# A change to a kernel

A Trainium2 kernel in Tile. Each change is traced through the code before it is run; then its result is given, and at the end why.

## The inputs

From the reference program:

~~~python
kernel_name = 'mk_conv_preact_d4_conv_nchw16_f64d04'
~~~

The reference program's inputs, by name, type and shape:

~~~text
x: float32 [16, 16, 256, 256]
L0_conv_weight: float32 [16, 16, 3, 3]
L1_conv_filter_w: float32 [16, 16, 5]
L2_conv_ty: float32 [1, 256]
L2_conv_tx: float32 [1, 256]
L2_conv_weights_pole1: complex64 [16, 16, 4]
L2_conv_weights_pole2: complex64 [16, 16, 4]
L2_conv_weights_residue: complex64 [16, 16, 4, 4]
L3_conv_weight_int8: float32 [16, 16, 3, 3]
L3_conv_scale_weight: float32 [16]
L3_conv_bias: float32 [16]
~~~

## The kernel

This version passes the check below. Parts that the changes do not touch are left out, as marked.

~~~python
from contextlib import ExitStack
import numpy as np
import concourse.bass as bass
import concourse.tile as tile
from concourse import bass_isa, mybir
from concourse._compat import with_exitstack
F32 = mybir.dt.float32
BF16 = mybir.dt.bfloat16
AF = mybir.ActivationFunctionType
ALU = mybir.AluOpType
AX = mybir.AxisListType
PSUM = bass.MemoryType.PSUM
DRAM = bass.MemoryType.DRAM
P = 128
C = 16
S = 8
R = 32
RC = 8
N = 256
NX = 129
NP = 4
KP = C * NP
ROUND = 12582912.0
TWO_PI = float(np.float32(2.0 * np.pi))
BELOW_TWO_PI = 6.283185
# ... lines 26 to 31 left out
    def cos(a, b):
        return np.cos(2.0 * np.pi * (np.outer(a, b) % N) / N)
    def sin(a, b):
        return np.sin(2.0 * np.pi * (np.outer(a, b) % N) / N)
# ... lines 36 to 81 left out
    at, where, cols = 0, {}, []
# ... lines 83 to 90 left out
CONST, ROWS, WHERE = constants()
def bc(ap, axis, count):
    ap = ap.unsqueeze(axis)
    shape = list(ap.shape)
    shape[axis] = count
    return ap.to_broadcast(shape)
@with_exitstack
def layers(ctx, tc, x, w0, w1, w3, sw, bias, ty, tx, p1a, p1b, p1c, p2a, p2b, p2c, resa, resb,
           const, rows, out):
    nc = tc.nc
    B = x.shape[0]
    BK = B * C
    BG = 4
    dram = ctx.enter_context(tc.tile_pool(name="dram", bufs=1, space=DRAM))
    x2d = [dram.tile([C, N, N], F32, tag=f"x2d{b}", name=f"x2d{b}") for b in range(B)]
    x3d = [dram.tile([C, N, N], F32, tag=f"x3d{b}", name=f"x3d{b}") for b in range(B)]
    alphad = dram.tile([N, 2, 2, 8, B // BG, NX, BG], F32, tag="alphad", name="alphad")
    mixd = dram.tile([N // 2, 4, C, 2, 2, B, 32], F32, tag="mixd", name="mixd")
    keep = ctx.enter_context(tc.tile_pool(name="keep", bufs=1))
    small = ctx.enter_context(tc.tile_pool(name="small", bufs=4))
    def table(pool, name):
        at, n = WHERE[name]
        t = pool.tile([P, n], F32, tag=f"c_{name}", name=f"c_{name}")
        nc.sync.dma_start(t, const[:, at : at + n])
        return t
    def tt(eng, o, a, b, op):
        eng.tensor_tensor(o, a, b, op)
    V, Q = nc.vector, nc.gpsimd
    MUL, ADD, SUB = ALU.mult, ALU.add, ALU.subtract
    strip = table(keep, "strip").rearrange("p (m s) -> p m s", s=S)
    bc2 = keep.tile([P, B, 8, 2], F32, tag="bc2", name="bc2")
    so = keep.tile([P, 1], F32, tag="so", name="so")
    bi = keep.tile([P, 1], F32, tag="bi", name="bi")
    nc.sync.dma_start(so, sw)
    nc.sync.dma_start(bi, bias)
    def rsqrt(pool, dst, var, shape):
        s = pool.tile(shape, F32, tag="rs_s", name="rs_s")
        r = pool.tile(shape, F32, tag="rs_r", name="rs_r")
        nc.scalar.activation(s, var, AF.Sqrt)
        V.reciprocal(r, s)
        tt(V, r, r, var, MUL)
        tt(V, r, r, s, ADD)
        V.tensor_scalar(r, r, 0.5, None, MUL)
        V.reciprocal(dst, r)
    def strip_weights(pool, src, taps, dtype, name, parts):
        raw = pool.tile([P, taps, C], F32, tag=f"{name}r", name=f"{name}r")
        nc.sync.dma_start(raw, src)
        n = sum(c for _, _, c, _ in parts)
        w = pool.tile([P, n, P], dtype, tag=name, name=name)
        for to, frm, count, m in parts:
            for i in range(count):
                tt(Q, w[:, to + i, :].rearrange("p (o s) -> p o s", s=S), bc(raw[:, frm + i, :], 2, S),
                   bc(strip[:, m, :], 1, C), MUL)
        return w
    def taps3x3(w, flip):
        taps = []
        for dy in (0, -1, 1):
            for dx in (0, -1, 1):
                ky, kx = (1 - dy, 1 - dx) if flip else (1 + dy, 1 + dx)
                far = None if dy == 0 else w[:, (9 if dy < 0 else 12) + kx, :]
                taps.append((dy, dx, w[:, 3 * ky + kx, :], far))
        return taps
    def conv(psum, v, taps, done):
        for t in range(R // 2):
            ps = psum.tile([P, 2, N], F32, tag="ps_c", name="ps_c")
# ... lines 156 to 168 left out
    def by_strip(d):
        return d.rearrange("c (s r) w -> (c s) r w", s=S)
    SL = 32
    CH = 4
    SC = SL // CH
    W1 = 264
    U = N + 3
    def by_slot(d, r, s0, n):
        return d.rearrange("c (y s r) w -> (c y) s r w", y=2, r=4)[:, s0 : s0 + n, r, :]
    quads = [slice(32 * r, 32 * r + 32) for r in range(4)]
    halves = [slice(0, 64), slice(64, 128)]
    with ExitStack() as es:
        wp = es.enter_context(tc.tile_pool(name="a_w", bufs=1))
        xp = es.enter_context(tc.tile_pool(name="a_x", bufs=2 * CH))
        op = es.enter_context(tc.tile_pool(name="a_o", bufs=3))
        sp = es.enter_context(tc.tile_pool(name="a_s", bufs=2))
        cp = es.enter_context(tc.tile_pool(name="a_c", bufs=4))
        ps_0 = es.enter_context(tc.tile_pool(name="a_ps_0", bufs=3, space=PSUM))
        ps_1 = es.enter_context(tc.tile_pool(name="a_ps_1", bufs=2, space=PSUM))
        ps_s = es.enter_context(tc.tile_pool(name="a_ps_s", bufs=1, space=PSUM))
        group, first, ones = table(wp, "group4"), table(wp, "first"), table(wp, "ones")
        wt0 = wp.tile([P, 12, 64], F32, tag="wt0", name="wt0")
        nc.sync.dma_start(wt0, w0)
        wt1 = wp.tile([P, 6 * 64], F32, tag="wt1", name="wt1")
        nc.sync.dma_start(wt1, w1)
        va, vb = (wp.tile([P, SL, N + 2], F32, tag=k, name=k) for k in ("va", "vb"))
        v1 = wp.tile([P, (SL + 1) * W1 + 8], F32, tag="v1", name="v1")
# ... lines 196 to 198 left out
        def cell(n, name):
            return cp.tile([P, n], F32, tag=name, name=name)
        class Chain:
            def __init__(self):
                self.mv = cell(6, "mv")
                self.m3 = self.mv.rearrange("p (k m) -> p k m", m=2)
                Q.memset(self.mv, 0.0)
            def take(self, k, st, pads=None):
                mv = self.m3[:, k, :]
                V.bn_aggr(mv, st.rearrange("p a b -> p (a b)"))
                if pads is not None:
                    f = U / N
                    d, e = cell(1, "pd"), cell(1, "pe")
                    Q.tensor_scalar(d, mv[:, 0:1], pads, None, SUB)
                    tt(Q, e, d, d, MUL)
                    Q.tensor_scalar(mv[:, 0:1], d, f, pads, MUL, ADD)
                    Q.tensor_scalar(e, e, 1.0 - f, mv[:, 1:2], MUL, ADD)
                    Q.tensor_scalar(mv[:, 1:2], e, f, None, MUL)
            def means(self):
                ps = ps_s.tile([P, 16], F32, tag="ps_gn", name="ps_gn")
                nc.tensor.matmul(ps[:, 0:6], lhsT=group, rhs=self.mv, start=True, stop=True)
                gm = self.gm = cell(6, "gm")
                V.tensor_copy(gm, ps[:, 0:6])
                self.g3 = gm.rearrange("p (k m) -> p k m", m=2)
                self.d, self.nm = cell(3, "gd"), cell(3, "nm")
                tt(Q, self.d, self.m3[:, :, 0], self.g3[:, :, 0], SUB)
                tt(Q, self.d, self.d, self.d, MUL)
                Q.tensor_scalar(self.nm, self.g3[:, :, 0], -1.0, None, MUL)
            def spreads(self):
                ps = ps_s.tile([P, 16], F32, tag="ps_gn", name="ps_gn2")
                nc.tensor.matmul(ps[:, 0:3], lhsT=group, rhs=self.d, start=True, stop=True)
                self.var, self.s = cell(3, "gv"), cell(3, "sq")
                V.scalar_tensor_tensor(self.var, ps[:, 0:3], 1e-5, self.g3[:, :, 1], ADD, ADD)
                nc.scalar.activation(self.s, self.var, AF.Sqrt)
            def roots(self):
                r, self.rs, self.bias = cell(3, "rr"), cell(3, "rs"), cell(1, "bi")
                V.reciprocal(r, self.s)
                tt(V, r, r, self.var, MUL)
                tt(V, r, r, self.s, ADD)
                V.tensor_scalar(r, r, 0.5, None, MUL)
                V.reciprocal(self.rs, r)
                tt(V, self.bias, self.nm[:, 0:1], self.rs[:, 0:1], MUL)
            def select(self):
                rn = cell(2, "rn")
                Q.tensor_copy(rn[:, 0:1], self.rs[:, 2:3])
                Q.tensor_scalar(rn[:, 1:2], self.nm[:, 2:3], 2.0, None, MUL)
                self.sel = cp.tile([P, 8, 2], F32, tag="sel", name="sel")
                tt(Q, self.sel, bc(rn, 1, 8), bc(first, 2, 2), MUL)
            def to_all(self, b):
                ps = ps_s.tile([P, 16], F32, tag="ps_gn", name="ps_b")
                nc.tensor.matmul(ps, lhsT=ones, rhs=self.sel.rearrange("p a b -> p (a b)"), start=True, stop=True)
                V.tensor_copy(bc2[:, b, :, :].rearrange("p a b -> p (a b)"), ps)
        class Sample:
            pass
        def new_sample(b):
            o = Sample()
            o.b, o.xt, o.outs = b, [None] * CH, []
            o.st0, o.st1 = (sp.tile([P, SL // 2, 6], F32, tag=k, name=f"{k}_{b}") for k in ("st0", "st1"))
            return o
        def load(o, c):
            o.xt[c] = xp.tile([P, SC, N], F32, tag="xt", name=f"xt{o.b}_{c}")
            for r in range(4):
                nc.sync.dma_start(o.xt[c][quads[r]], by_slot(x[o.b], r, SC * c, SC))
        def see(o, c, part):
            for t in range(2 * part, 2 * part + 2):
                V.bn_stats(o.st0[:, SC // 2 * c + t, :], o.xt[c][:, 2 * t : 2 * t + 2, :].rearrange("p a b -> p (a b)"))
        def windows(o, g, c):
            def act(rows_, slots, src):
                scale, bias = g.rs[rows_, 0:1], g.bias[rows_]
                nc.scalar.activation(va[rows_, slots, 1 : 1 + N], src, AF.Identity, bias=bias, scale=scale)
                for to, frm in ((0, N - 1), (1 + N, 0)):
                    Q.tensor_scalar(va[rows_, slots, to : to + 1], src[:, :, frm : frm + 1], scale, bias, MUL, ADD)
# ... lines 271 to 275 left out
            yield
            n = SC if c + 1 < CH else SC - 1
            act(q3, slice(s0 + 1, s0 + 1 + n), o.xt[c][q3, 0:n, :])
            yield
            nc.sync.dma_start(vb[32:96, s0 : s0 + SC, :], va[32:96, s0 : s0 + SC, :])
            lo = max(s0, 1)
            for q_ in (quads[0], q3):
                nc.sync.dma_start(vb[q_, lo - 1 : s0 + SC - 1, :], va[q_, lo : s0 + SC, :])
                if c == 0:
                    nc.sync.dma_start(vb[q_, SL - 1 : SL, :], va[q_, 0:1, :])
            yield
        def layer0(o, t):
            ps = ps_0.tile([P, 2, N], F32, tag="ps_0", name="ps_0")
            for j in range(3):
                for h, (v, edge) in enumerate(((va, 0), (vb, SL - 1))):
# ... lines 291 to 293 left out
                    for k, (lo, hi, w) in enumerate(work):
                        nc.tensor.matmul(ps[halves[h], lo:hi, :], lhsT=wt0[:, w, :],
                                         rhs=v[:, 2 * t + lo : 2 * t + hi, j : j + N],
                                         start=j == 0 and k == 0, stop=j == 2 and hi == 2)
            k = 2 * t % SC
            xr = o.xt[2 * t // SC][:, k : k + 2, :]
            tt(V, xr, xr, ps, ADD)
            V.bn_stats(o.st1[:, t, :], xr.rearrange("p a b -> p (a b)"))
        def scaled(o, g):
            o.g = g
            o.w1 = sp.tile([P, 6 * 64], F32, tag="w1s", name="w1s")
            Q.tensor_scalar(o.w1, wt1, g.rs[:, 1:2], None, MUL)
            tt(Q, o.w1[:, 0:P], o.w1[:, 0:P], eye, ADD)
        def skewed(o, c, r, on_v=False):
            q_ = quads[r]
            to = v1s[q_, SC * c : SC * c + SC, 7 - r : 7 - r + N]
            if on_v:
                V.tensor_scalar(to, o.xt[c][q_], o.g.nm[q_, 1:2], None, ADD)
            else:
                nc.scalar.activation(to, o.xt[c][q_], AF.Identity, bias=o.g.nm[q_, 1:2])
            if c + 1 == CH and r == 3:
                Q.tensor_copy(v1s[0:64, SL, :], v1s[0:64, 0, :])
        def layer1(o, t):
            ps = ps_1.tile([P, 2, 512], F32, tag="ps_1", name="ps_1")
            for k in range(2):
                s = 2 * t + k
                before, after = (s - 1, 128) if s else (SL - 1, 192), (s + 1, 256 if s + 1 < SL else 320)
                for first_, pair in ((True, ((s, 4, 0), (s, 4, 64))),
                                     (False, ((before[0], 0, before[1]), (after[0], 8, after[1])))):
                    for h, (at, shift, w) in enumerate(pair):
                        lo = at * W1 + shift
                        nc.tensor.matmul(ps[halves[h], k, 0:U], lhsT=o.w1[:, w : w + 64], rhs=v1[:, lo : lo + U],
                                         start=first_, stop=not first_)
            k = 2 * t % SC
            if k == 0:
                o.outs.append(op.tile([P, SC, U], F32, tag="x2s", name="x2s"))
            to, mu = o.outs[-1][:, k : k + 2, :], o.g.g3[:, 1, 0:1]
            if t < T // 2 - 1:
                nc.scalar.activation(to, ps[:, :, 0:U], AF.Identity, bias=mu)
            else:
                V.tensor_scalar(to, ps[:, :, 0:U], mu, None, ADD)
        def leave(o, c):
            for r in range(4):
                q_ = quads[r]
                for lo, n in ((0, 3 - r), (U - r, r)):
                    if n:
                        Q.tensor_copy(o.outs[c][q_, :, lo : lo + n], bc(bc(o.g.g3[q_, 1, 0], 1, SC), 2, n))
            for r in range(4):
                Q.dma_start(by_slot(x2d[o.b], r, SC * c, SC), o.outs[c][quads[r], :, 3 - r : 3 - r + N])
            if c == 0:
                o.st2 = sp.tile([P, SL, 6], F32, tag="st2", name=f"st2_{o.b}")
        def leave_stats(o, slots):
            for s_ in slots:
                if s_ < SL:
                    V.bn_stats(o.st2[:, s_, :], o.outs[s_ // SC][:, s_ % SC, :])
        es.enter_context(tc.manual_schedule(engines={
            mybir.EngineType.PE, mybir.EngineType.DVE, mybir.EngineType.Activation, mybir.EngineType.Pool}))
        T = SL // 2
        LAG = 5
        def half0(b):
            past = samples[b - 1] if b else None
            older = samples[b - 2] if b > 1 else None
            nxt = new_sample(b + 1) if b + 1 < B else None
            samples.append(nxt)
            for t in range(T):
                layer0(samples[b], t)
                if past:
                    for k in range(4 * t // 3, min(4 * (t + 1) // 3, 16)):
                        skewed(past, k // 4, k % 4)
                if older and t < LAG:
                    leave_stats(older, range(2 * (T - LAG + t), 2 * (T - LAG + t) + 2))
                if nxt:
                    if t in (4, 7, 10, 13):
                        load(nxt, (t - 4) // 3)
                    if t > 7 and (t - 8) % 3 < 2:
                        see(nxt, (t - 8) // 3, (t - 8) % 3)
        def half1(b):
            o = samples[b] if b < B else None
            past = samples[b - 1] if b else None
            nxt = samples[b + 1] if b + 1 < B else None
            older = samples[b - 2] if b > 1 else None
            g = Chain()
            w = (step for c in range(CH) for step in windows(nxt, g, c)) if nxt else iter(())
            for t in range(T):
                if past:
# ... lines 379 to 383 left out
                if t == 0:
                    if o:
                        g.take(1, o.st1)
                    if older:
                        g.take(2, older.st2, older.g.g3[:, 1, 0:1])
                if nxt and 1 <= t < 3:
                    see(nxt, CH - 1, t - 1)
                if nxt and t == 3:
                    g.take(0, nxt.st0)
                if t == 4:
# ... lines 394 to 396 left out
                if t == 6:
                    g.roots()
                if t == 13 and o:
                    scaled(o, g)
                if t > 6:
                    next(w, None)
                    next(w, None)
                if older and t == 10:
                    g.select()
                if older and t == 12:
                    g.to_all(b - 2)
        samples = [new_sample(0)]
# ... lines 409 to 418 left out
        for c in range(CH):
            for _ in windows(samples[0], g, c):
                pass
        for b in range(B):
            half0(b)
# ... lines 424 to 437 left out
    late = ctx.enter_context(tc.tile_pool(name="late", bufs=1))
    gall = late.tile([P, B, P], F32, tag="gall", name="gall")
    def over_step(pool, t, name):
        d = pool.tile([P, 2], F32, tag=f"d_{name}", name=f"d_{name}")
        nc.sync.dma_start(d, t[:, 0:2].to_broadcast([P, 2]))
        r = pool.tile([P, 1], F32, tag=f"r_{name}", name=f"r_{name}")
        tt(V, r, d[:, 1:2], d[:, 0:1], SUB)
        V.tensor_scalar(r, r, float(N), None, MUL)
        V.reciprocal(r, r)
        return r
    FC = 8
    HC = 2
    new = lambda pool, shape, name: pool.tile([P, *shape], F32, tag=name, name=name)
    between = ExitStack()
    late2 = between.enter_context(tc.tile_pool(name="late2", bufs=1))
    t2 = new(late2, [HC, C, NX, 2], "t2")
    wy = new(late2, [N], "wy")
    pyr, pyi, py2 = (new(late2, [HC, C], k) for k in ("pyr", "pyi", "py2"))
    mod, alone, imag, real = (table(late2, k) for k in ("mod", "alone", "imag", "real"))
    blocks = [slice(k * P // 4, (k + 1) * P // 4) for k in range(4)]
    def sums_over_q(pool, psum):
        turn, turn_q = table(pool, "turn"), table(pool, "turn_q")
        vi = table(pool, "vi").rearrange("p (v i) -> p v i", v=2)
        wx = new(pool, [NX], "wx")
        for w, t, lo, n in ((wy, ty, 0, N), (wx, tx, 2 * N, NX)):
            rs = over_step(pool, t, f"c{lo}")
            for v in range(2):
                nc.sync.dma_start(w[64 * v : 64 * v + 64],
                                  rows[:, lo + v * n : lo + (v + 1) * n].to_broadcast([64, n]))
            V.tensor_scalar(w, w, rs, TWO_PI, MUL, MUL)
        pxr, pxi, px2 = (new(pool, [HC, C], k) for k in ("pxr", "pxi", "px2"))
        cf = new(pool, [HC * C, 4, NP], "cf")
        for k, at in enumerate(blocks):
            nc.sync.dma_start(pyr[at], p1c[0])
# ... lines 472 to 474 left out
        for v in range(2):
            nc.sync.dma_start(cf[64 * v : 64 * v + 64].rearrange("p n m q -> p (n m q)"), resb)
        yield
        for t, k in ((pyi, 0), (pxi, 0)):
            V.tensor_scalar(t, t, turn[:, k : k + 1], None, MUL)
# ... lines 480 to 482 left out
        V.tensor_scalar(pxr, pxr, turn[:, 3:4], None, MUL)
        tt(Q, cf, cf, bc(bc(turn_q, 1, HC * C), 3, NP), MUL)
        yield
        KQ = 4
        for h in range(HC):
            for k0 in range(0, C, KQ):
                e, g = new(pool, [KQ, NX], "qe"), new(pool, [KQ, NX], "qg")
                of = lambda c: bc(c[:, h, k0 : k0 + KQ], 2, NX)
                tt(Q, e, bc(wx, 1, KQ), of(pxi), SUB)
                nc.scalar.activation(g, e, AF.Square)
                tt(Q, g, g, of(px2), ADD)
                yield
                V.reciprocal(g, g)
                yield
                V.scalar_tensor_tensor(e, e, turn[:, 2:3], of(pxr), MUL, ADD)
                tt(V, e, e, g, MUL)
                w = new(pool, [2 * KQ, 2, 8, 8], "qw")
                c0 = h * C + k0
                for v in range(2):
                    tt(Q, w[:, :, v], bc(cf[:, c0 : c0 + KQ].rearrange("p n (m r) q -> p (n m) (r q)", m=2), 3, 8),
                       bc(bc(vi[:, v], 1, 8), 1, 2 * KQ), MUL)
                yield
                for k in range(KQ):
                    ps = psum.tile([P, 512], F32, tag="ps_a", name="ps_t")
                    for m in range(2):
                        nc.tensor.matmul(ps[:, m * NX : (m + 1) * NX], start=m == 0, stop=m == 1, rhs=e[:, k],
                                         lhsT=w[:, 2 * k + m].rearrange("p v r i -> p (v r i)"), skip_group_check=True)
                    nc.scalar.copy(t2[:, h, k0 + k].rearrange("p x r -> p r x"),
                                   ps[:, 0 : 2 * NX].rearrange("p (r x) -> p r x", r=2))
                    if k % 2:
                        yield
        a = new(pool, [HC, C], "qa")
        Q.tensor_copy(a, t2[:, :, :, 0, 0])
        Q.tensor_scalar(t2[:, :, :, 0, 0], t2[:, :, :, 0, 1], -1.0, None, MUL)
        Q.tensor_copy(t2[:, :, :, 0, 1], a)
        yield
    with ExitStack() as es:
        wp = es.enter_context(tc.tile_pool(name="b_w", bufs=1))
        ps_y = es.enter_context(tc.tile_pool(name="b_ps_y", bufs=3, space=PSUM))
        ps_a = es.enter_context(tc.tile_pool(name="b_ps_a", bufs=3, space=PSUM))
        ps_d = es.enter_context(tc.tile_pool(name="b_ps_d", bufs=2, space=PSUM))
# ... lines 524 to 526 left out
        hats = [wp.tile([P, 2, C, 2, KP], F32, tag=f"hat{m}", name=f"hat{m}") for m in range(2)]
        rt = wp.tile([P, C, 2, KP], F32, tag="rt", name="rt")
        xp = es.enter_context(tc.tile_pool(name="b_x", bufs=4))
        up = es.enter_context(tc.tile_pool(name="b_u", bufs=3))
        yp = es.enter_context(tc.tile_pool(name="b_y", bufs=3))
        ap_ = es.enter_context(tc.tile_pool(name="b_a", bufs=3))
        with ExitStack() as tmp:
            tp = tmp.enter_context(tc.tile_pool(name="b_t", bufs=1))
            full = table(tp, "full").rearrange("p (h m f) -> p h m f", m=2, h=2)
            nat, diag = table(tp, "nat"), table(tp, "diag")
            for m, (t, pole) in enumerate(((ty, p1b), (tx, p2b))):
                rs = over_step(tp, t, f"b{m}")
                w = tp.tile([P, 2], F32, tag=f"wn{m}", name=f"wn{m}")
                V.tensor_scalar(w, nat, rs, TWO_PI, MUL, MUL)
                pr, pi, h = (tp.tile([P, C * KP], F32, tag=k, name=f"{k}{m}") for k in ("pr", "pi", "h"))
                nc.sync.dma_start(pr, pole[0:1, :].to_broadcast([P, C * KP]))
                nc.sync.dma_start(pi, pole[1:2, :].to_broadcast([P, C * KP]))
                re, im, nre = (tp.tile([P, 2, C * KP], F32, tag=k, name=f"{k}{m}") for k in
                               ("re", "im", "nre"))
                nw = tp.tile([P, 2], F32, tag=f"nw{m}", name=f"nw{m}")
                V.tensor_scalar(nw, w, -1.0, None, MUL)
                tt(Q, h, pr, pr, MUL)
                for o in range(2):
                    e, g = (tp.tile([P, C * KP], F32, tag=f"{k}{o}", name=f"{k}{m}{o}") for k in ("e", "g"))
# ... lines 551 to 557 left out
                for o in range(2):
                    for i in range(0, C, 8):
                        cols = slice(i * KP, (i + 8) * KP)
                        for r, parts_ in enumerate(((re, im), (im, nre))):
                            ps = ps_y.tile([P, 8, KP], F32, tag="ps_y", name="ps_hat")
                            for k, v_ in enumerate(parts_):
                                nc.tensor.matmul(ps.rearrange("p i k -> p (i k)"), lhsT=full[:, o, k],
                                                 rhs=v_[:, o, cols], start=k == 0, stop=k == 1)
                            nc.scalar.copy(hats[m][:, o, i : i + 8, r, :], ps)
            res = tp.tile([P, 2, C, NP], F32, tag="res", name="res")
            for r in range(2):
                for h in range(2):
                    nc.sync.dma_start(res[h * KP : (h + 1) * KP, r], resa[r])
            for r in range(2):
                tt(V, rt[:, :, r, :].rearrange("p i (k q) -> p i k q", q=NP), bc(res[:, r], 2, C),
                   bc(bc(diag, 1, C), 3, NP), MUL)
        lp = es.enter_context(tc.tile_pool(name="b_l", bufs=2))
        cp = es.enter_context(tc.tile_pool(name="b_c", bufs=2 * BG))
        gp = es.enter_context(tc.tile_pool(name="b_g", bufs=2))
        qp = es.enter_context(tc.tile_pool(name="b_q", bufs=1))
        rows2 = alphad.rearrange("(p s) h r i q x b -> p s h r i q (x b)", s=2)
        es.enter_context(tc.manual_schedule(engines={mybir.EngineType.PE}))
        def quarters(b, g):
            xt = xp.tile([P, 2, 2, N], F32, tag="xt", name="xt")
            nc.sync.dma_start(xt, x2d[b].rearrange("c (h p) w -> p c h w", p=P)[:, 2 * g : 2 * g + 2])
            u = up.tile([P, 2, 2, N], F32, tag="u", name="u")
            V.scalar_tensor_tensor(u[:, 0], xt[:, :, 0, :], bc2[:, b, g, 1:2], xt[:, :, 1, :], ADD, ADD)
            tt(Q, u[:, 1], xt[:, :, 0, :], xt[:, :, 1, :], SUB)
            qd = up.tile([P, 2, 2, 2, P], F32, tag="qd", name="qd")
            for c, op_ in enumerate((ADD, SUB)):
                tt(V, qd[:, c], u[:, :, :, 0:P], u[:, :, :, P:N], op_)
            return qd
        def forth(b, i, v):
            y = yp.tile([P, 2, 3 * P], F32, tag="y", name="y")
            for c in range(2):
                ps = ps_y.tile([P, 512], F32, tag="ps_y", name="ps_y")
                to = ps[:, 0 : 2 * P].rearrange("p (r a f) -> p r a f", r=2, a=2)
                for a in range(2):
                    nc.tensor.matmul(to[:, :, a, :], lhsT=v[:, c, a, i % 2, :], start=a == 0, stop=a == 1,
                                     rhs=y1[:, a].rearrange("p (r f) -> p r f", r=2))
                for a in range(2):
                    nc.tensor.matmul(ps[:, 2 * P : 3 * P], lhsT=v[:, c, a, i % 2, :], start=False, stop=a == 1,
                                     rhs=hats[0][:, a, i].rearrange("p r k -> p (r k)"), skip_group_check=True)
                nc.scalar.activation(y[:, c, :], ps[:, 0 : 3 * P], AF.Copy, scale=bc2[:, b, i // 2, 0:1])
            return y
        def across(b, i, y, al, acc):
            sums = []
            for part, f in ((0, x1), (1, x2)):
                ps = ps_a.tile([P, 512], F32, tag="ps_a", name="ps_a")
                for c, (lo, hi) in enumerate(((0, 65), (65, NX))):
                    nc.tensor.matmul(ps[:, 0 : 2 * NX].rearrange("p (r x) -> p r x", r=2)[:, :, lo:hi],
                                     lhsT=y[:, c, part * P : (part + 1) * P], start=c == 0, stop=c == 1,
                                     rhs=f[:, 2 * lo : 2 * hi].rearrange("p (r x) -> p r x", r=2))
                sums.append(ps[:, 0 : 2 * NX])
            pc = ap_.tile([P, 2 * NX], F32, tag="pc", name="pc")
            nc.scalar.copy(pc, sums[0])
            flat = lambda t: t.rearrange("p r x -> p (r x)")
            V.scalar_tensor_tensor(flat(al[:, 0, :, :, b % BG]), sums[1], not0, pc, MUL, ADD)
# ... lines 616 to 620 left out
            ps = ps_d.tile([P, P], F32, tag="ps_d", name="ps_d")
            for c in range(2):
                nc.tensor.matmul(ps, lhsT=y[:, c, 2 * P :], start=c == 0, stop=c == 1,
                                 rhs=hats[1][:, c, i].rearrange("p r k -> p (r k)"))
            to = acc if i == 0 else gp.tile([P, 2, 2, KP], F32, tag="prod", name="prod")
            tt(V, to, bc(ps.rearrange("p (r k) -> p r k", r=2), 1, 2), bc(rt[:, i], 2, 2), MUL)
            if i:
                tt(Q, acc, acc, to, ADD)
        def project(b, acc):
            pt = gp.tile([P, 2, KP], F32, tag="pt", name="pt")
            qt = gp.tile([P, 2, KP], F32, tag="qt", name="qt")
            tt(V, pt[:, 0, :], acc[:, 0, 0, :], acc[:, 1, 1, :], SUB)
            tt(V, pt[:, 1, :], acc[:, 0, 1, :], acc[:, 1, 0, :], ADD)
            V.tensor_scalar(qt[:, 0, :], pt[:, 1, :], -1.0, None, MUL)
            V.tensor_copy(qt[:, 1, :], pt[:, 0, :])
            ps = ps_d.tile([P, P], F32, tag="ps_d", name="ps_g")
            for w, t in ((m1, pt), (m2, qt)):
                nc.tensor.matmul(ps, lhsT=w, rhs=t.rearrange("p r k -> p (r k)"), start=w is m1, stop=w is m2)
            V.tensor_copy(gall[:, b, :], ps)
        before, accs, due = None, [], []
        aside = sums_over_q(qp, ps_a)
        order = [(b0 + b, i) for b0 in range(0, B, BG) for i in range(0, C, 2) for b in range(BG)]
        for n, (b, i0) in enumerate(order):
            v = quarters(b, i0 // 2)
            if b % BG == 0:
                als = [lp.tile([P, 2, 2, NX, BG], F32, tag=f"al{k}", name=f"al{k}") for k in range(2)]
            if i0 == 0:
                accs.append(cp.tile([P, 2, 2, KP], F32, tag="acc", name="acc"))
            for k in range(2):
                y = forth(b, i0 + k, v)
                if due:
                    project(*due.pop())
                if before:
                    across(*before)
                    if before[1] == C - 1:
                        due.append((before[0], before[-1]))
                before = (b, i0 + k, y, als[k], accs[b])
            if n > 7 and n % 2:
                next(aside, None)
        across(*before)
        project(B - 1, before[-1])
        for _ in aside:
            pass
    with ExitStack() as es:
        ps_s = es.enter_context(tc.tile_pool(name="c_ps_s", bufs=2, space=PSUM))
        ps_m = es.enter_context(tc.tile_pool(name="c_ps_m", bufs=4, space=PSUM))
        zp = es.enter_context(tc.tile_pool(name="c_z", bufs=1))
        fp = es.enter_context(tc.tile_pool(name="c_f", bufs=2))
        lp = es.enter_context(tc.tile_pool(name="c_l", bufs=2))
        sp = es.enter_context(tc.tile_pool(name="c_s", bufs=2))
        gp = es.enter_context(tc.tile_pool(name="c_g", bufs=3))
        op = es.enter_context(tc.tile_pool(name="c_o", bufs=3))
        NF = N // 4
        FB = 4 * B // BG
        def poles(e8):
            af = afs[e8] = new(fp, [HC, 2, C, FC], "af")
            e, g = new(fp, [HC, C, FC], "ae"), new(fp, [HC, C, FC], "ag")
            for h in range(HC):
                tt(V, e[:, h], bc(wy[:, FC * e8 : FC * e8 + FC], 1, C), bc(pyi[:, h], 2, FC), SUB)
            yield
            tt(V, g, e, e, MUL)
            yield
            tt(V, g, g, bc(py2, 3, FC), ADD)
            yield
            V.reciprocal(g, g)
            yield
            for k, at in enumerate(blocks):
                tt(V, af[at, :, 1 - k % 2], e[at], g[at], MUL)
                yield
                tt(V, af[at, :, k % 2], g[at], bc(pyr, 3, FC)[at], MUL)
                yield
        KC = 8
        afs, lss, sks = {}, {}, {}
        def masked(n, k0):
            if n == NF:
                return
            ls = []
            for h in range(HC):
                l = new(lp, [KC, 4, 2, 8], f"l{h}")
                for r in range(2):
                    a = afs[n // 2][:, h, r, k0 : k0 + KC, n % 2 * 4 : n % 2 * 4 + 4]
                    tt(Q, l[:, :, :, r], bc(a, 3, 8), bc(bc(mod, 1, 4), 1, KC), MUL)
                ls.append(l.rearrange("p k f r i -> p k (f r i)"))
            lss[n, k0] = ls
        def system(n):
            sk = sks[n] = new(sp, [NX, 2 * C], "sk")
            for k0 in range(0, C, KC):
                masked(*((n, KC) if k0 == 0 else (n + 1, 0)))
                ls = lss.pop((n, k0))
                for k in range(k0, k0 + KC, 2):
                    ps = ps_s.tile([P, 2, 512], F32, tag="ps_s", name="ps_s")
                    for d in range(2):
                        for h in range(HC):
                            nc.tensor.matmul(ps[64 * h : 64 * h + 64, d, 0 : 2 * NX], lhsT=ls[h][:, k + d - k0],
                                             rhs=t2[:, h, k + d].rearrange("p x r -> p (x r)"), start=True, stop=True)
                        if d:
                            copy = V.tensor_copy if n == 0 and k % 4 else nc.scalar.copy
                            copy(sk[:, :, 2 * k : 2 * k + 4].rearrange("p x (k r) -> p x k r", r=2),
                                 ps[:, :, 0 : 2 * NX].rearrange("p k (x r) -> p x k r", r=2))
                        yield
        PX = 32
        GX = 8
        def load(n, h, f, to):
            rows_ = slice(64 * h + 16 * f, 64 * h + 16 * f + 16)
            nc.sync.dma_start(zs[n % 2][rows_, 4 * to : 4 * to + 4].rearrange("p q x b -> p (q x b)"),
                              alphad[4 * n + f, h].rearrange("r i q x b -> (r i) (q x b)"))
        def leave(n, p_):
            nc.sync.dma_start(mixd[2 * n + p_].rearrange("t k r u b g -> (t k r) (u b g)"),
                              obs[n][:, p_].rearrange("p u b g -> p (u b g)"))
        es.enter_context(tc.manual_schedule(engines={
            mybir.EngineType.PE, mybir.EngineType.DVE, mybir.EngineType.Activation, mybir.EngineType.Pool}))
        zs = [new(zp, [FB, NX, BG], f"z{k}") for k in range(2)]
        V.memset(zs[0], 0.0)
        Q.memset(zs[1], 0.0)
        for h in range(HC):
            for f in range(4):
                for to in ((0, 1) if f < 2 else (f,)):
                    load(0, h, f, to)
        for e8 in range(2):
            for _ in poles(e8):
                pass
        masked(0, 0)
        for to in range(2):
            block = zs[0][:, 4 * to : 4 * to + 4]
            V.tensor_scalar(block, block, alone[:, to : to + 1], None, MUL)
        for _ in system(0):
            pass
        def moves(n, at):
            if n and at in (2, 5):
                leave(n - 1, at // 3)
            if n == 1 and at == 0:
                Q.memset(zs[0][:, 0:8], 0.0)
            if n + 1 < NF and at % 3 == 1 and at < 24:
                part = at // 3
                h, f = part % 2, part // 2
                V.memset(zs[(n + 1) % 2][64 * h : 64 * h + 64, 4 * f, 0, 0:1], 0.0)
                load(n + 1, h, f, f)
        obs = {}
        coming = iter(())
        for n in range(NF):
            z, sk = zs[n % 2], sks.pop(n)
            steps = system(n + 1) if n + 1 < NF else iter(())
            ob = obs[n] = new(op, [2, 2, B, PX], "ob")
            def product(to, x_):
                nc.tensor.matmul(to, lhsT=sk[:, x_], rhs=z[:, :, x_], start=True, stop=True)
            for at in range(PX):
                if at % GX == 0:
                    ps = ps_m.tile([P, GX, 4 * B], F32, tag="ps_m", name="ps_m")
                if at == PX // 2 and n % 2 == 0 and n // 2 + 2 < NF // 2:
                    coming = poles(n // 2 + 2)
                moves(n, at)
                for a in range(4):
                    product(ps[32 * a : 32 * a + 32, at % GX], 1 + PX * a + at)
                if at % GX == GX - 1:
                    v = ps.rearrange("p g (n s b) -> p g n s b", n=2, s=2)
                    other = gp.tile([P, GX, 2, B], F32, tag="other", name="other")
                    nc.scalar.copy(other, v[:, :, :, 1])
                    for u, op_ in enumerate((ADD, SUB)):
                        tt(V, ob[:, :, u, :, at - GX + 1 : at + 1].rearrange("p n b g -> p g n b"), v[:, :, :, 0], other, op_)
                if at == GX:
                    first = slice(0, 32)
                    pe = ps_m.tile([P, GX, 4 * B], F32, tag="ps_m", name="ps_e")
                    product(pe[first, 0], 0)
                    alone_ = gp.tile([P, 2, 2, B], F32, tag="alone_", name="alone_")
                    V.tensor_copy(alone_[first], pe[first, 0].rearrange("p (n s b) -> p n s b", n=2, s=2))
                    for u, (op_, new_, old) in enumerate(((ADD, imag, real), (SUB, real, imag))):
                        e = gp.tile([P, 2, B], F32, tag=f"e{u}", name=f"e{u}")
                        to = ob[first, :, u, :, 0]
                        tt(Q, e[first], alone_[first, :, 0], alone_[first, :, 1], op_)
                        Q.tensor_scalar(e[first], e[first], new_[first], None, MUL)
                        Q.tensor_scalar(to, to, old[first], None, MUL)
                        tt(Q, to, to, e[first], ADD)
                if at % 2:
                    next(steps, None)
                if at % 4 == 2:
                    next(coming, None)
            for _ in steps:
                pass
        for p_ in range(2):
            leave(NF - 1, p_)
    between.close()
    last_ = ctx.enter_context(tc.tile_pool(name="last", bufs=1))
    mv3 = last_.tile([P, BK, 2], F32, tag="mv3", name="mv3")
    mx3 = last_.tile([P, BK], F32, tag="mx3", name="mx3")
    mn3 = last_.tile([P, BK], F32, tag="mn3", name="mn3")
    a3 = last_.tile([P, B], F32, tag="a3", name="a3")
    b3 = last_.tile([P, B], F32, tag="b3", name="b3")
    with ExitStack() as es:
        wp = es.enter_context(tc.tile_pool(name="d_w", bufs=1))
        ps_f = es.enter_context(tc.tile_pool(name="d_ps_f", bufs=2, space=PSUM))
        ps_z = es.enter_context(tc.tile_pool(name="d_ps_z", bufs=3, space=PSUM))
        ps_o = es.enter_context(tc.tile_pool(name="d_ps_o", bufs=3, space=PSUM))
# ... lines 813 to 815 left out
        exps = [wp.tile([P, C, 2, P], F32, tag=f"exp{m}", name=f"exp{m}") for m in range(2)]
        op = es.enter_context(tc.tile_pool(name="d_o", bufs=3))
        with ExitStack() as tmp:
            tp = tmp.enter_context(tc.tile_pool(name="d_t", bufs=1))
            quarter, sign = table(tp, "quarter"), table(tp, "sign")
            for m, (t, pole) in enumerate(((ty, p1a), (tx, p2a))):
                tb = tp.tile([P, N], F32, tag="tb", name=f"tb{m}")
                nc.sync.dma_start(tb, t[:, :].to_broadcast([P, N]))
                pr, pi = (tp.tile([P, C], F32, tag=k, name=f"{k}{m}") for k in ("dpr", "dpi"))
# ... lines 825 to 829 left out
                a, u = (tp.tile([P, C, N], F32, tag=k, name=f"{k}{m}") for k in ("da", "du"))
                ex = tp.tile([P, C, N], F32, tag="dex", name=f"dex{m}")
                tt(V, a, bc(tb, 1, C), bc(pr, 2, N), MUL)
                nc.scalar.activation(ex, a, AF.Exp)
                tt(V, u, bc(tb, 1, C), bc(pi, 2, N), MUL)
                V.tensor_scalar(u, u, quarter, None, ADD)
                V.tensor_scalar(a, u, ROUND, ROUND, ADD, SUB)
# ... lines 837 to 843 left out
        fp = es.enter_context(tc.tile_pool(name="d_f", bufs=3))
        tp = es.enter_context(tc.tile_pool(name="d_zt", bufs=5))
        zp = es.enter_context(tc.tile_pool(name="d_z", bufs=3))
        xp = es.enter_context(tc.tile_pool(name="d_x", bufs=4))
        BD = 8
        cells = [(a, c) for a in range(2) for c in range(2)]
        def along_y(b, k, ot):
            ps = ps_z.tile([P, 2, 2, P], F32, tag="ps_z", name="ps_z")
            for a, c in cells:
                for t in range(4):
                    r, half = t // 2, t % 2
                    nc.tensor.matmul(ps[32 * t : 32 * t + 32, a, c, :], lhsT=ot[:, a, k % 2, 2 * c + half, r, b % BD],
                                     rhs=inv[:, a, r], start=True, stop=True)
            zt = tp.tile([P, 2, 2, P], F32, tag="zt", name="zt")
            nc.scalar.copy(zt, ps)
            return zt
        def along_x(b, k, zt, fs, xt):
            ps = ps_o.tile([P, 2, 2, P], F32, tag="ps_o", name="ps_o")
            for a, c in cells:
                nc.tensor.matmul(ps[:, a, c, :], lhsT=zt[:, a, c, :], rhs=last[:, c, :], start=True, stop=False)
                nc.tensor.matmul(ps[:, a, c, :], lhsT=fs[:, k % 2, a, :], rhs=exps[1][:, k, c, :], start=False, stop=True)
            rq = zp.tile([P, 2, 2, P], F32, tag="rq", name="rq")
            nc.scalar.copy(rq, ps)
            w = zp.tile([P, 2, 2, P], F32, tag="w", name="w")
            for h, op_ in enumerate((ADD, SUB)):
                tt(Q, w[:, h], rq[:, 0], rq[:, 1], op_)
            o = zp.tile([P, 2, 2, P], F32, tag="o", name="o")
# ... lines 871 to 876 left out
            st = small.tile([P, 6], F32, tag="st3", name="st3")
# ... lines 878 to 882 left out
        with tc.manual_schedule(engines={mybir.EngineType.PE}):
            before = []
            for k, b in [(k, b) for k in range(0, C, 2) for b in range(B)]:
                if b % BD == 0:
                    ot = op.tile([P, 2, 2, 4, 2, BD, 32], F32, tag="ot", name="ot")
# ... lines 888 to 895 left out
                xt = xp.tile([P, 2, 2, N], F32, tag="xt3", name="xt3")
                nc.sync.dma_start(xt, x2d[b][k : k + 2].rearrange("c (h p) w -> p c h w", p=P))
                fs = fp.tile([P, 2, 2, P], F32, tag="fs", name="fs")
                ps = ps_f.tile([P, 512], F32, tag="ps_f", name="ps_f")
                nc.tensor.matmul(ps, lhsT=gall[:, b, :], start=True, stop=True,
                                 rhs=exps[0][:, k : k + 2].rearrange("p k a y -> p (k a y)"))
                nc.scalar.copy(fs.rearrange("p k a y -> p (k a y)"), ps)
                now = [(b, k_, along_y(b, k_, ot), fs, xt) for k_ in (k, k + 1)]
                for args in before:
# ... lines 905 to 908 left out
        tp = es.enter_context(tc.tile_pool(name="d_e", bufs=1))
        G2 = BK // 2
        new = lambda shape, name: tp.tile(shape, F32, tag=name, name=name)
        ps = ps_f.tile([P, 512], F32, tag="ps_f", name="ps_avg")
        nc.tensor.matmul(ps[:, 0 : 2 * BK], lhsT=mean, rhs=mv3.rearrange("p n m -> p (n m)"),
                         start=True, stop=True)
        avg = new([P, G2, 2, 2], "avg")
        V.tensor_copy(avg.rearrange("p g c m -> p (g c m)"), ps[:, 0 : 2 * BK])
        gm, gv, d = new([P, G2], "gm3"), new([P, G2], "gv3"), new([P, G2, 2], "d3")
        tt(V, gm, avg[:, :, 0, 0], avg[:, :, 1, 0], ADD)
        V.tensor_scalar(gm, gm, 0.5, None, MUL)
        pair = lambda t: t.rearrange("p (g c) -> p g c", c=2)
        tt(V, d, mv3.rearrange("p (g c) m -> p g c m", c=2)[:, :, :, 0], bc(gm, 2, 2), SUB)
        tt(V, d, d, d, MUL)
        ps = ps_f.tile([P, 512], F32, tag="ps_f", name="ps_var")
        nc.tensor.matmul(ps[:, 0:BK], lhsT=mean, rhs=d.rearrange("p g c -> p (g c)"), start=True, stop=True)
        tt(V, d, avg[:, :, :, 1], pair(ps[:, 0:BK]), ADD)
        tt(V, gv, d[:, :, 0], d[:, :, 1], ADD)
        V.tensor_scalar(gv, gv, 0.5, 1e-5, MUL, ADD)
        rstd = new([P, G2], "rstd3")
        rsqrt(tp, rstd, gv, [P, G2])
        far = new([P, G2, 2], "far3")
        tt(V, far, pair(mx3), bc(gm, 2, 2), SUB)
        tt(V, d, bc(gm, 2, 2), pair(mn3), SUB)
        tt(V, far, far, d, ALU.max)
        tt(V, far, far, bc(rstd, 2, 2), MUL)
        top, top_all, inv_scale = new([P, 1], "top"), new([P, 1], "top_all"), new([P, 1], "inv_scale")
        V.tensor_reduce(top, far.rearrange("p g c -> p (g c)"), AX.X, ALU.max)
        Q.partition_all_reduce(top_all, top, P, bass_isa.ReduceOp.max)
        V.tensor_scalar(top_all, top_all, 1.0 / 128.0, None, MUL)
        V.reciprocal(inv_scale, top_all)
        tt(V, so, so, top_all, MUL)
        sc, sh = new([P, B, 8], "sc3"), new([P, B, 8], "sh3")
        by_b = lambda t: t.rearrange("p (b g) -> p b g", b=B)
        V.tensor_scalar(sc, by_b(rstd), inv_scale, None, MUL)
        tt(V, sh, sc, by_b(gm), MUL)
        V.tensor_scalar(sh, sh, -1.0, None, MUL)
        pick = new([P, B, 8, 2], "pick3")
        for src, to in ((sc, a3), (sh, b3)):
            tt(V, pick, bc(src, 3, 2), bc(chan.rearrange("p (g c) -> p g c", c=2), 1, B), MUL)
            V.tensor_reduce(to, pick, AX.XY, ADD)
    with ExitStack() as es:
        wp = es.enter_context(tc.tile_pool(name="e_w", bufs=1))
        xp = es.enter_context(tc.tile_pool(name="e_x", bufs=3))
        up = es.enter_context(tc.tile_pool(name="e_u", bufs=3))
        rp = es.enter_context(tc.tile_pool(name="e_r", bufs=4))
        ps_c = es.enter_context(tc.tile_pool(name="e_ps", bufs=6, space=PSUM))
        wt = strip_weights(wp, w3, 9, BF16, "wt3", [(0, 0, 9, 0), (9, 0, 3, 3), (12, 6, 3, 4)])
        taps = taps3x3(wt, False)
        qs = [wp.tile([P, R, 260], BF16, tag=f"q{k}", name=f"q{k}") for k in range(2)]
# ... lines 959 to 961 left out
        for b in range(B):
            xt = xp.tile([P, R, N], F32, tag="xt4", name=f"xt4_{b}")
            q = qs[b % 2]
            for r in range(0, R, RC):
                rr = slice(r, r + RC)
                nc.sync.dma_start(xt[:, rr, :], by_strip(x3d[b])[:, rr, :])
                u = up.tile([P, RC, N], F32, tag="u", name="u")
# ... lines 969 to 971 left out
            def done(t, ps):
                o = rp.tile([P, 2, N], F32, tag="o", name="o")
                nc.scalar.activation(o, ps, AF.Identity, bias=bi, scale=so)
                xr = xt[:, 2 * t : 2 * t + 2, :]
                tt(V, xr, xr, o, ADD)
                if (2 * t + 2) % RC == 0:
                    rr = slice(2 * t + 2 - RC, 2 * t + 2)
                    Q.dma_start(by_strip(out[b])[:, rr, :], xt[:, rr, :])
            conv(ps_c, q, taps, done)
def laid_out(inputs):
    def parts(a, *axes):
        v = np.ascontiguousarray(a).view(np.float32).reshape(*a.shape, 2)
        return v.transpose(v.ndim - 1, *axes)
    def per_strip(a):
        return np.repeat(np.ascontiguousarray(a).reshape(C, -1), S, axis=0)
    def halves(a):
        a = a.reshape(*a.shape[:2], 2, 8, *a.shape[3:]).swapaxes(2, 3)
        return a.reshape(2, -1, *a.shape[3:])
    def placed(outs, taps):
        w = np.zeros((4, C, 2, len(outs), C, 2), np.float32)
        for row, q, to, tap, pairs in taps:
            for y, z in pairs:
                w[q, :, y, outs.index(to), :, z] = tap
        return w.reshape(P, -1)
    def by_q(a):
        part = lambda o, m: np.stack([a[r if o == m else 1 - r] for r in range(2)], 3)
        a = np.stack([np.stack([part(o, m) for m in range(2)], 3) for o in range(2)])
        return a.reshape(2 * a.shape[1], -1)
    own, other = ((0, 0), (1, 1)), ((0, 1), (1, 0))
    w0, cols = inputs["L0_conv_weight"].transpose(1, 2, 3, 0), []
    for outs, start, edge in (((0, 1), -1, -1), ((2, 3), 1, 4)):
        for at_edge in (own, other):
            for dx in (-1, 0, 1):
                cols.append(placed(outs, [(r, r % 4, to, w0[:, 1 + to - r, 1 - dx], at_edge if r == edge else own)
                                          for r in range(start, start + 4) for to in outs if abs(r - to) < 2]))
    conv0 = np.stack(cols, 1)
# ... lines 1008 to 1038 left out
def kernel(**inputs):
    import concourse.bacc as bacc
    from concourse.bass_utils import run_bass_kernel_spmd
    nc = bacc.Bacc("TRN2", target_bir_lowering=False, num_devices=1)
    given = laid_out({k: np.asarray(v) for k, v in inputs.items()})
    arrays = {f"in_{k}_dram": v for k, v in given.items()}
    args = [nc.dram_tensor(k, v.shape, F32, kind="ExternalInput").ap() for k, v in arrays.items()]
    out = nc.dram_tensor("out_0_dram", given["x"].shape, F32, kind="ExternalOutput").ap()
    with tile.TileContext(nc) as tc:
        layers(tc, *args, out)
    r = run_bass_kernel_spmd(nc, [arrays], core_ids=[0])
    return r.results[0]["out_0_dram"]
~~~

## The check

Each version is built for the chip and then run in the instruction-level simulator with its race detector on. The run must end, and the outputs must be finite and agree with the reference within bounds. A version can fail by a data race, a semaphore race, a deadlock, NaN or inf, wrong values, a read of memory that it has not written, or a refusal by the build. The simulator fills memory that was never written with NaN and refuses most reads of bytes that still belong to an earlier tile. Tile gives a tile its slot at its first write; tiles of one tag take their slots in the order in which the code first writes them, while other ready work may be reordered; a deadlock over slots is found when the kernel is built.

## Change 1, to the kernel above

~~~diff
--- before.py
+++ after.py
@@ -667,14 +667,15 @@
         zp = es.enter_context(tc.tile_pool(name="c_z", bufs=1))
         fp = es.enter_context(tc.tile_pool(name="c_f", bufs=2))
         lp = es.enter_context(tc.tile_pool(name="c_l", bufs=2))
-        sp = es.enter_context(tc.tile_pool(name="c_s", bufs=2))
+        sp = es.enter_context(tc.tile_pool(name="c_s", bufs=4))
         gp = es.enter_context(tc.tile_pool(name="c_g", bufs=3))
-        op = es.enter_context(tc.tile_pool(name="c_o", bufs=3))
+        op = es.enter_context(tc.tile_pool(name="c_o", bufs=2))
+        ep = es.enter_context(tc.tile_pool(name="c_e", bufs=1))
         NF = N // 4
         FB = 4 * B // BG
         def poles(e8):
             af = afs[e8] = new(fp, [HC, 2, C, FC], "af")
-            e, g = new(fp, [HC, C, FC], "ae"), new(fp, [HC, C, FC], "ag")
+            e, g = new(ep, [HC, C, FC], "ae"), new(ep, [HC, C, FC], "ag")
             for h in range(HC):
                 tt(V, e[:, h], bc(wy[:, FC * e8 : FC * e8 + FC], 1, C), bc(pyi[:, h], 2, FC), SUB)
             yield
@@ -689,35 +690,39 @@
                 yield
                 tt(V, af[at, :, k % 2], g[at], bc(pyr, 3, FC)[at], MUL)
                 yield
-        KC = 8
+        KC = 4
+        NE = N // FC
         afs, lss, sks = {}, {}, {}
-        def masked(n, k0):
-            if n == NF:
+        def masked(e8, k0):
+            if e8 == NE:
                 return
             ls = []
             for h in range(HC):
-                l = new(lp, [KC, 4, 2, 8], f"l{h}")
+                l = new(lp, [KC, FC, 2, 8], f"l{h}")
                 for r in range(2):
-                    a = afs[n // 2][:, h, r, k0 : k0 + KC, n % 2 * 4 : n % 2 * 4 + 4]
-                    tt(Q, l[:, :, :, r], bc(a, 3, 8), bc(bc(mod, 1, 4), 1, KC), MUL)
+                    a = afs[e8][:, h, r, k0 : k0 + KC]
+                    tt(Q, l[:, :, :, r], bc(a, 3, 8), bc(bc(mod, 1, FC), 1, KC), MUL)
                 ls.append(l.rearrange("p k f r i -> p k (f r i)"))
-            lss[n, k0] = ls
-        def system(n):
-            sk = sks[n] = new(sp, [NX, 2 * C], "sk")
+            lss[e8, k0] = ls
+        def system(e8):
+            for n in range(2):
+                sks[2 * e8 + n] = new(sp, [NX, 2 * C], "sk")
             for k0 in range(0, C, KC):
-                masked(*((n, KC) if k0 == 0 else (n + 1, 0)))
-                ls = lss.pop((n, k0))
+                masked(*((e8, k0 + KC) if k0 + KC < C else (e8 + 1, 0)))
+                ls = lss.pop((e8, k0))
                 for k in range(k0, k0 + KC, 2):
-                    ps = ps_s.tile([P, 2, 512], F32, tag="ps_s", name="ps_s")
-                    for d in range(2):
-                        for h in range(HC):
-                            nc.tensor.matmul(ps[64 * h : 64 * h + 64, d, 0 : 2 * NX], lhsT=ls[h][:, k + d - k0],
+                    for h in range(HC):
+                        ps = ps_s.tile([P, 2, 512], F32, tag="ps_s", name="ps_s")
+                        for d in range(2):
+                            nc.tensor.matmul(ps[:, d, 0 : 2 * NX], lhsT=ls[h][:, k + d - k0],
                                              rhs=t2[:, h, k + d].rearrange("p x r -> p (x r)"), start=True, stop=True)
-                        if d:
-                            copy = V.tensor_copy if n == 0 and k % 4 else nc.scalar.copy
-                            copy(sk[:, :, 2 * k : 2 * k + 4].rearrange("p x (k r) -> p x k r", r=2),
-                                 ps[:, :, 0 : 2 * NX].rearrange("p k (x r) -> p x k r", r=2))
-                        yield
+                            if d:
+                                for n in range(2):
+                                    copy = V.tensor_copy if e8 == 0 and n else nc.scalar.copy
+                                    copy(sks[2 * e8 + n][64 * h : 64 * h + 64, :, 2 * k : 2 * k + 4]
+                                         .rearrange("p x (k r) -> p x k r", r=2),
+                                         ps[64 * n : 64 * n + 64, :, 0 : 2 * NX].rearrange("p k (x r) -> p x k r", r=2))
+                            yield
         PX = 32
         GX = 8
         def load(n, h, f, to):
@@ -759,14 +764,16 @@
         coming = iter(())
         for n in range(NF):
             z, sk = zs[n % 2], sks.pop(n)
-            steps = system(n + 1) if n + 1 < NF else iter(())
+            if n % 2 == 0:
+                steps = system(n // 2 + 1) if n + 2 < NF else iter(())
+                next(steps, None)
             ob = obs[n] = new(op, [2, 2, B, PX], "ob")
             def product(to, x_):
                 nc.tensor.matmul(to, lhsT=sk[:, x_], rhs=z[:, :, x_], start=True, stop=True)
             for at in range(PX):
                 if at % GX == 0:
                     ps = ps_m.tile([P, GX, 4 * B], F32, tag="ps_m", name="ps_m")
-                if at == PX // 2 and n % 2 == 0 and n // 2 + 2 < NF // 2:
+                if at == 0 and n % 2 == 0 and n // 2 + 2 < NE:
                     coming = poles(n // 2 + 2)
                 moves(n, at)
                 for a in range(4):
@@ -792,10 +799,11 @@
                         tt(Q, to, to, e[first], ADD)
                 if at % 2:
                     next(steps, None)
-                if at % 4 == 2:
+                if at % 3 == 2:
                     next(coming, None)
-            for _ in steps:
-                pass
+            if n % 2:
+                for _ in steps:
+                    pass
         for p_ in range(2):
             leave(NF - 1, p_)
     between.close()
~~~

### Trace

1. The diff in order, stated without judgement.
   - Pools: `c_s` goes from 2 to 4 buffers (tag `sk`), `c_o` from 3 to 2 (tag `ob`), and a new `c_e` with one buffer takes `ae` and `ag` from `c_f`.
   - `KC` goes from 8 to 4, and `NE = N // FC` is 32.
   - `masked(e8, k0)` builds `l0`/`l1` as `[4, 8, 2, 8]`, covering all eight frequencies of one `af`.
   - `system(e8)` makes two `sk` tiles. Each matmul now writes 128 rows of one bank of `ps_s`, and two copies move 64-row halves into `sks[2*e8+n][64*h:...]`.
   - Main loop: `system` starts on even n, followed by one `next`; `poles` starts at `at == 0` and steps at `at % 3 == 2`; `steps` is drained on odd n.

2. Does the space fit? `load` writes `4 * to` up to slot 15, so FB is 16 and B is 16. Bytes per partition in the c section:
   - `z0`, `z1`: 16·129·4·4 = 33024 each, 66048 together.
   - `sk`: 129·32·4 = 16512, times 4 = 66048.
   - `ob`: 2·2·16·32·4 = 8192, times 2 = 16384.
   - `l0`, `l1`: 4·8·2·8·4 = 2048, times two tags and two buffers = 8192.
   - `af`: 2048·2 = 4096. `ae`, `ag`: 1024 each = 2048.
   - `c_g`: (1024 + 256 + 128 + 128)·3 = 4608.

   That makes 167424. Outside it, `t2` is 33024, `gall` 8192, `wy` 1024, `pyr`/`pyi`/`py2` 384, the four small tables about 128 padded, `bc2` 1024, `so` and `bi` 64, `strip` about 160 if it has five masks, and `small` about 128. These come to 44128, and the whole is 211552. The Trainium skill's SBUF page leaves about 208 KiB after the descriptor scratch. The sum fits with about 1,200 bytes spare. The width of `strip` is set in `constants`, partly left out, and could alter this only by many hundreds of bytes.

3. PSUM: `ps_s` is 4096 bytes, two banks, times two buffers; `ps_m` is 8·64·4 = 2048, one bank, times four. That is eight banks, unchanged. Each `ps_s` matmul output is 258 fp32 in its own 512-column bank with `start=True, stop=True`, so no `ps_s` group shares a bank and no partial sum of it can be cleared.

4. Are the shapes and the row map right? `afs[e8][:, h, r, k0 : k0 + KC]` is `[P,4,8]`; `bc(a, 3, 8)` gives `[P,4,8,8]`; `mod` broadcast by `FC` and then `KC` gives `[P,4,8,8]`; `l[:, :, :, r]` is the same. Flattened `(f r i)` is 128 columns, so PSUM row = 16f + 8r + i. Old step n used frequencies `n % 2 * 4 + f`, so its 64 rows are now rows 64(n%2) to 64(n%2)+63. The copy takes `ps[64 * n : 64 * n + 64]` into `sk[64 * h : 64 * h + 64]`, the rows where the old matmul for h placed them. Columns `2*k : 2*k+4` for k = 0, 2, ..., 14 fill all 32, and both h values fill all 128 rows. No element of `sk` stays unwritten.

5. Are the shifted copies legal? For h = 1, n = 0 the input starts at partition 0 and the output at 64. The Trainium skill's page on DVE state counts engine channels from each instruction's start partition, and the skill's hang rule concerns two SBUF inputs in different quadrants. These copies have one input, in PSUM. No stated rule covers ScalarE for such a shift, but an operand carries its own start address and the instruction one channel count. Both engines may read PSUM, and the output is SBUF.

6. Could the two copies collide in a bank? In `system(0)` n = 0 is on ScalarE and n = 1 on VectorE, both reading the same `ps`. Tile orders two engines on one bank, and rows 0–63 and 64–127 are different quadrants anyway, which the skill's PSUM page finds clean.

7. Does `system` finish before its tiles are used? The `yield` stands in the `d` loop: 8 pairs · 2 h · 2 d = 32 yields. Nexts: one at the start of even n, 16 at odd `at`, then 16 more in odd n, 33 in total. The 32nd, holding the last copies, falls at n = 1, `at` = 29, and the odd-n drain closes any rest. `sks.pop(2)` comes after that. `sks.pop(1)` is served by `system(0)`. At n = 60 `system(31)` runs; at n = 62 `steps` is empty, and tiles 62 and 63 already exist.

8. Is `lss` always there? `system(e8)` calls `masked` for (e8,4), (e8,8), (e8,12), (e8+1,0) ahead of each `pop`; (0,0) is made before the loop. At e8 = 31 `masked(32, 0)` returns at once and nothing pops it.

9. Is `af` ready when `masked(e8 + 1, 0)` reads it? `poles` has 12 yields, four plus eight. It gets 10 nexts in even n and 10 in odd n, so the last `af` write of `poles(2)` is at n = 1, `at` = 5. `masked(2, 0)` comes with `k0` = 12, the 25th next: 17 are spent by the end of n = 0, so it is the eighth of n = 1, `at` = 15. The write is issued first, and Tile adds the wait between DVE and Pool. The last pole set, `poles(31)`, starts at n = 58 and is read at n = 59, with the same margin.

10. Can slot reuse deadlock under the manual order of four engines?
    - `af2` is first written at n = 0, `at` = 14, over `af0`, whose readers all lie in `system(0)`. `af3` starts in n = 2 over `af1`; its last reader, `masked(1, 12)`, is the 17th next, at n = 0, `at` = 31.
    - `ae`/`ag`, one buffer: the next `poles` starts after 20 nexts have exhausted the last one; the two initial calls run whole.
    - `sk4` is first written at n = 2 over `sk0`, read in n = 0; `sk5` over `sk1`, read in n = 1.
    - `ob[n]` is first written at `at` = 7 over `ob[n-2]`, whose stores were issued at `at` = 2 and 5 of n-1.
    - `l0`/`l1`: `masked(e8, 8)` reuses the slot whose matmuls were issued in the previous `k0`.

    Each wait points at an instruction already earlier in the code, so no cycle forms. Two-deep `ps_s` likewise waits only on earlier copies.

11. Weighing: no fault came out. The riskiest new access is the read of `afs[e8 + 1]` in `masked(e8 + 1, 0)`, closed by `if at == 0 and n % 2 == 0` with `if at % 3 == 2`, which finish the poles ten positions earlier. What remains is the narrow space margin and the 64-row partition shift. The forecast is that the version passes.

Verdict before the run: it passes the check (chance of passing: 87 in 100).

### Result

The version passed the check. It also gave the right result on a Trainium2 chip.

## Why change 1 passed

A near version read memory that it had not written, or went out of bounds:

~~~text
RuntimeError: Attempt to read data for sbuf tensor af_18465 (id: 1819) accessed memory that's potentially conflicting with
  - af_18057 (line 450, id: 1784)
~~~

From that version to this one:

~~~diff
--- before.py
+++ after.py
@@ -774,5 +774,5 @@
                 if at % GX == 0:
                     ps = ps_m.tile([P, GX, 4 * B], F32, tag="ps_m", name="ps_m")
-                if at == 0 and n % 2 and n // 2 + 2 < NE:
+                if at == 0 and n % 2 == 0 and n // 2 + 2 < NE:
                     coming = poles(n // 2 + 2)
                 moves(n, at)
@@ -800,5 +800,5 @@
                 if at % 2:
                     next(steps, None)
-                if at % 4 == 2:
+                if at % 3 == 2:
                     next(coming, None)
             if n % 2:
~~~

The easiest place to break is `masked(e8 + 1, 0)`, which reads `afs[e8]` for the next eight frequencies. `poles` fills that tile in steps from the main loop.

In `system(1)` this call opens `k0` = 12, at the 25th `next(steps, None)`. One comes at the start of n = 0 and 16 within it, so it falls at n = 1, `at` = 15.

`poles(2)` needs 12 nexts to issue its last `af` write. Started by `at == 0 and n % 2 == 0`, stepping at `at % 3 == 2`, it gets 10 in n = 0. The 12th is at n = 1, `at` = 5, ahead of the read in code order, so Tile can order Pool behind VectorE.

The near version starts at odd n and steps at `at % 4 == 2`. By n = 1, `at` = 15 only four nexts have run, ending at `V.reciprocal(g, g)`, with no `af` write issued. The message fits: a read of `af_18465` meets bytes of `af_18057`. The pool has two `af` buffers, so these are likely `af` 2 over `af` 0.

The parity line decides. With the near parity, `at % 3 == 2` would give only five nexts by then; with even n, `at % 4 == 2` would place the 12th at `at` = 14, one position ahead (both not run).

The rule comes from the message and the check's text: a tile must be written, in code order, before it is read.

The trace in hindsight. Step 9 decided it, naming the very read that the near version broke. Its counts hold: 12 yields, 10 nexts per n, last write at n = 1, `at` = 5, read at `at` = 15. No step that the verdict rests on is false; step 10 is only loose in placing all readers of `af0` in `system(0)`, since `masked(0, 0)` reads it just before, which is earlier still. The about 1,200 spare bytes in step 2 rest partly on guessed table widths, as `constants` is partly left out; the build's acceptance settles that the tiles fit, not the exact remainder. The chip's right result, not the simulator's pass, settles that the shifted 64-row copies in step 5 worked on the chip. The slot order in step 10 built without a deadlock.

To carry over. When a step-wise producer such as `poles` feeds a step-wise consumer whose reads move earlier, count the nexts of both up to the first read, and check that the producer's last write is issued before it, including the parity of the trip that starts it.
